# A change to a kernel

A Trainium2 kernel in raw Bass. Each change is traced through the code before it is run; then its result is given, and at the end why.

## The kernel

This version passes the check below. Parts that the changes do not touch are left out, as marked.

~~~python
import itertools
import math
from contextlib import ExitStack, contextmanager
import concourse.bass as bass
from concourse import mybir
ALU = mybir.AluOpType
ACT = mybir.ActivationFunctionType
AX_X = mybir.AxisListType.X
F32 = mybir.dt.float32
F32R = mybir.dt.float32r
F16 = mybir.dt.float16
BF16 = mybir.dt.bfloat16
# ... lines 13 to 25 left out
def row_parts(rows):
    whole = rows - rows % 16
    return ((0, whole), (whole, rows))
# ... lines 29 to 50 left out
def wait_item(eng, sem, step, ago=0):
# ... lines 52 to 60 left out
class Kernel:
    def __init__(self, nc, x, src):
        self.nc = nc
        self.N, self.D = x.shape
        self.P = divisor(self.N)
        self.T = self.N // self.P
# ... lines 67 to 70 left out
    def sb(self, name, shape, dt=F32):
        return self.ctx.enter_context(self.nc.sbuf_tensor(name, shape, dt))
    def sem(self, name):
        self.stage_sems.append(self.nc.alloc_semaphore(name))
        return self.stage_sems[-1]
    @contextmanager
    def stage(self, name):
        self.stage_sems = []
# ... lines 79 to 87 left out
def stage_front(k, ends, x_cols, w, w_turned, atts, x_sb, gat, a_src_rows, log_rows):
    nc, P, T, N, E, H = k.nc, k.P, k.T, k.N, k.E, k.H
    G, R, W, RING, SUMS = k.groups, k.reach, k.span, 40, 3
# ... lines 91 to 94 left out
    cols = slice(k.pad_left, k.pad_left + k.chunks)
    K, M = w.shape[0] // 128, w.shape[1]
    CH = M // H
# ... lines 98 to 115 left out
    with k.stage("stage_front") as ctx:
        def sb(what, shape, dt=F32):
            return ctx.enter_context(nc.sbuf_tensor(f"{what}_fr", shape, dt))
# ... lines 119 to 139 left out
        att = sb("att", [CH, 2, H])
# ... lines 141 to 150 left out
        turned = [k.sem(f"turned{i}_fr") for i in range(2)]
# ... lines 152 to 161 left out
        block = ctx.enter_context(nc.Block("front"))
# ... lines 163 to 225 left out
        def _(pool):
            pool.memset(k.ident[:], 0.0).then_inc(zeroed, 1)
            pool.memset(att_blocks[:], 0.0).then_inc(att_zeroed, 1)
            pool.iota(group_base[:], [[k.P, k.groups]], base=0, channel_multiplier=0,
                      allow_small_or_imprecise_dtypes=True).then_inc(based, 1)
            pool.iota(k.node_row[:], [[1, N]], base=0, channel_multiplier=0,
                      allow_small_or_imprecise_dtypes=True).then_inc(based, 1)
            pool.wait_ge(zeroed, 1)
            pool.affine_select(out=k.ident[:], in_=k.ident[:], compare_op=ALU.not_equal, fill=1.0,
                               base=0, pattern=[[-1, 128]], channel_multiplier=1).then_inc(ident_made, 1)
            pool.memset(k.ones[:], 1.0).then_inc(ident_made, 1)
            pool.memset(k.ones_row[:], 1.0).then_inc(ident_made, 1)
# ... lines 238 to 513 left out
def stage_count_all(k):
    nc, P, T, N = k.nc, k.P, k.T, k.N
    name = "count_all"
    R = divisor(k.chunks, 8)
    groups = k.chunks // R
    batches = [(R * b // 3, R * (b + 1) // 3) for b in range(3)]
    with k.stage("stage_count_all") as ctx:
# ... lines 521 to 528 left out
        block = ctx.enter_context(nc.Block(name))
# ... lines 530 to 532 left out
        def _(dve):
            dve.sem_inc(hot_free, R)
            with dve.Fori(0, T) as t:
                with dve.Fori(0, groups) as g:
                    for r in range(R):
                        c = k.pad_left + g * R + r
                        dve.wait_ge(hot_free, (t * groups + g) * R + r + 1)
                        dve.tensor_scalar(src_hot[:, r], k.node_row[0:P, :], k.end_cols[:, 0, bass.ds(c, 1)], None,
                                          ALU.is_equal).then_inc(src_ready, 1)
        @block.tensor
        def _(pe):
            def group(t, slot, g, first, last):
                for r in range(R):
                    pe.wait_ge(src_ready, (t * groups + g) * R + r + 1)
                    pe.wait_ge(dst_ready, (t * groups + g) * R + r + 1)
                    for a, n in pieces(N):
                        product = pe.matmul(sums(slot, a, n), dst_hot[:, r], src_hot[:, r, a:a + n],
                                            start=first and r == 0, stop=last and r == R - 1)
                    product.then_inc(hot_free, 1)
            def tile(t, slot):
                pe.wait_ge(sums_free, t + 1)
                group(t, slot, 0, True, False)
                with pe.Fori(1, groups - 1) as g:
                    group(t, slot, g, False, False)
                group(t, slot, groups - 1, False, True)
            with pe.Fori(0, T // 2) as i:
                tile(i * 2, 0)
                tile(i * 2 + 1, 1)
        @block.scalar
        def _(act):
            act.sem_inc(sums_free, 2)
            def group(t, g):
                done = (t * groups + g) * R
                for b in range(len(batches) + 1):
                    if b < len(batches):
                        lo, hi = batches[b]
                        for r in range(lo, hi):
                            act.activation(distance[:, r], k.node_row[0:P, bass.ds(t * P, P)], ACT.Abs,
                                           bias=k.minus_targets[:, bass.ds(k.pad_left + g * R + r, 1)]).then_inc(distance_done, 1)
# ... lines 572 to 597 left out
    nc, P, T, N = k.nc, k.P, k.T, k.N
# ... lines 599 to 613 left out
        block = ctx.enter_context(nc.Block("logs"))
# ... lines 615 to 617 left out
        def _(sp):
            sp.wait_ge(rows_done, T)
            for t in range(T):
                own = slice(t * P, (t + 1) * P)
                sp.dma_start(log_rows[own, own], plain_diag[:, t]).then_inc(diag_stored, 16)
            sp.wait_ge(diag_stored, 16 * T)
        @block.gpsimd
        def _(pool):
            pool.memset(least[:], LEAST_COUNT).then_inc(least_set, 1)
            pool.sem_inc(tile_done, 2)
            with pool.Fori(0, T // 2) as i:
                for slot in range(2):
                    t = i * 2 + slot
                    pool.wait_ge(tile_done, t + 1)
                    pool.tensor_tensor(loop_counts[:, slot], diag(t), k.ident[0:P, 0:P], ALU.add).then_inc(loops_added, 1)
        @block.scalar
        def _(act):
            act.preload_act_table_set(EXP_LN)
            act.wait_ge(least_set, 1)
            def step(s):
                wait_item(act, rows_done, s, ago=2)
                act.activation(logs[:, s.slot], k.log_counts[:, s.item, :], ACT.Ln, bias=least[:])
                act.wait_ge(tile_done, s.item + 1)
                wait_item(act, loops_added, s)
                act.activation(loop_logs[:, s.slot], loop_counts[:, s.slot], ACT.Ln, bias=least[:]).then_inc(logs_ready, 1)
            run_steps(act, T, 0, step)
        @block.vector
        def _(dve):
            def step(s):
                last = s.back(2)
                if last.live():
                    wait_item(dve, rows_done, last)
                    dve.tensor_tensor(diag(last.item), loop_logs[:, last.slot], loop_fence[:, last.slot], ALU.min
                                      ).then_inc(tile_done, 1)
                if s.live():
                    dve.tensor_scalar(fence[:, s.slot], k.log_counts[:, s.item, :], -0.5, -2 * NO_EDGE, ALU.add, ALU.mult)
                m = s.back(1)
                if m.live():
                    wait_item(dve, fences_ready, m)
                    wait_item(dve, logs_ready, m)
                    block_at = bass.ds(m.item * P, P)
                    dve.tensor_tensor(plain_diag[:, m.item, :], logs[:, m.slot, block_at], fence[:, m.slot, block_at], ALU.min)
                    dve.tensor_tensor(k.log_counts[:, m.item, :], logs[:, m.slot], fence[:, m.slot], ALU.min
                                      ).then_inc(rows_done, 1)
                if s.live():
                    wait_item(dve, loops_added, s)
                    dve.tensor_scalar(loop_fence[:, s.slot], loop_counts[:, s.slot], -0.5, -2 * NO_EDGE, ALU.add, ALU.mult
                                      ).then_inc(fences_ready, 1)
            run_steps(dve, T, 2, step)
class GatBuffers:
    def __init__(self, k, ctx, hidden):
        nc, P, T, N, D, H = k.nc, k.P, k.T, k.N, k.D, k.H
        self.nc, self.hidden = nc, hidden
        self.gap1 = ctx.enter_context(nc.sbuf_tensor("a_dst_gap1", [P, T, H], F32))
        self.spread = [nc.alloc_semaphore(f"a_spread{i}") for i in range(2)]
# ... lines 673 to 675 left out
        places = [nc.sbuf_base + (-nc.sbuf_base) % 32]
# ... lines 677 to 681 left out
        self.moments, self.inverse = k.early_moments, k.early_inverse
        self.h1 = self.at("h1", [128, 2, T, BANK], F32, self.HIDDEN)
        self.rows = self.at("rows1", [P, T, hidden], F32, self.ROWS)
        self.pair = self.at("a_pair", [128, 2, 2, N], F32, self.PAIR)
# ... lines 686 to 690 left out
    def at(self, name, shape, dt, place):
        return self.nc.alloc_sbuf_tensor_at(name, shape, dt, offset=place)
def stage_gat(k, gat, w2, bias1, atts, bias2, x, a_src_rows, log_rows, turned_w, next_w, next_source):
    nc, P, T, N, D, H = k.nc, k.P, k.T, k.N, k.D, k.H
# ... lines 695 to 703 left out
    A = gat.EARLY
# ... lines 705 to 708 left out
    CH = (gat.hidden // H, w2.shape[1] // H)
    with k.stage("stage_gat") as ctx:
        def sb(what, shape, dt=F32):
            return ctx.enter_context(nc.sbuf_tensor(f"{what}_gat", shape, dt))
# ... lines 713 to 734 left out
        neg_max, sums, sums_safe, inverse = (sb(what, [P, T]) for what in ("neg_max", "sums", "sums_safe", "inverse"))
# ... lines 736 to 761 left out
        block = ctx.enter_context(nc.Block("gat"))
# ... lines 763 to 772 left out
        def turned(u):
# ... lines 774 to 831 left out
        def _(pe):
# ... lines 833 to 880 left out
            def spread(j):
# ... lines 882 to 912 left out
        def _(act):
# ... lines 914 to 926 left out
            def save_out(u):
# ... lines 928 to 930 left out
                cols = slice(head * CH[layer], (head + 1) * CH[layer])
# ... lines 932 to 1026 left out
        def _(dve):
# ... lines 1028 to 1052 left out
            def invert(u):
                t = place(u)[2]
                dve.wait_ge(sum_safe, u + 1)
                dve.reciprocal(inverse[:, t:t + 1], sums_safe[:, t:t + 1]).then_inc(inverted, 1)
# ... lines 1057 to 1145 left out
class LayerBuffers:
    def __init__(self, k, ctx, gat, base, hidden):
        nc, P, T, N, D, H = k.nc, k.P, k.T, k.N, k.D, k.H
        C, W, CH = D // 128, 2 * P, D // H
# ... lines 1150 to 1160 left out
        self.wq = self.q_first + 8 * H * W
# ... lines 1162 to 1171 left out
    def at(self, name, shape, dt, place):
        return self.nc.alloc_sbuf_tensor_at(name, shape, dt, offset=place)
# ... lines 1174 to 1182 left out
def stage_qkv(k, places, x, x_cols, sources, weights, ready, loaded, bq, q_rows, q_first, k_halves, v_rows, logs, log_rows,
              gat, x_rows):
    nc, P, T, N, D, H = k.nc, k.P, k.T, k.N, k.D, k.H
    C, CH = D // 128, D // H
    W, CHUNKS = 2 * P, T // 2
    SCALE = float(CH) ** -0.5
    closing = k.layer == 0
    A = gat.EARLY
    LATE = range(A, T)
    with k.stage(f"stage_qkv{k.layer}") as ctx:
        def sb(what, shape, dt=F32):
            return ctx.enter_context(nc.sbuf_tensor(f"{what}_qkv{k.layer}", shape, dt))
        def at(what, shape, dt, place):
            return places.at(f"{what}_qkv{k.layer}", shape, dt, place)
# ... lines 1197 to 1200 left out
        bias, scaled_bias = sb("bias", [128, C]), sb("scaled_bias", [128, C])
# ... lines 1202 to 1206 left out
        k.q_stored = nc.alloc_semaphore(f"q_stored{k.layer}")
# ... lines 1208 to 1211 left out
        if closing:
            e = at("e", [P, 2, D], F32, places.e)
            neg_max, sums, shift, logs_of = (sb(what, [P, T]) for what in ("neg_max", "sums", "shift", "logs_of"))
            stats, moments = sb("stats", [P, T - A, 6]), sb("moments", [P, T - A, 2])
            spread, deviation, inverse = (sb(what, [P, T - A]) for what in ("spread", "deviation", "inverse"))
            max_done, exp_done, logs_done, shift_done, added, stats_done, moments_done, spread_done, deviation_done, \
                inverse_done, normed, turned, cols_saved, rows_stored = (
# ... lines 1219 to 1221 left out
        block = ctx.enter_context(nc.Block(f"qkv{k.layer}"))
# ... lines 1223 to 1236 left out
        def nodes(s):
            return slice(s * W, (s + 1) * W)
# ... lines 1239 to 1241 left out
        def _(sp):
            for j in range(loaded, 3):
                for c in range(C):
                    sp.dma_start(weights[j][0][:, c], sources[j][c * 128:(c + 1) * 128, :]).then_inc(w_loaded[j][c], 16)
# ... lines 1246 to 1251 left out
            def store_rows(t):
                sp.wait_ge(normed, t + 1)
# ... lines 1254 to 1292 left out
            sp.dma_start(x_cols.rearrange("(c p) n -> p c n", p=128), x[:]).then_inc(x_stored, 16)
# ... lines 1294 to 1304 left out
        def _(pe):
            def turn(t):
                pe.wait_ge(normed, t + 1)
# ... lines 1308 to 1311 left out
                block_t.then_inc(turned, 1)
# ... lines 1313 to 1361 left out
        def _(act):
            def cut_x(s):
# ... lines 1364 to 1367 left out
                for c in range(C if s == 0 else 0):
                    act.copy(x_high[:, 0, c], x[:, c, nodes(0)]).then_inc(high_done, 1)
                if s > 0:
                    act.copy(x_high[:, s % 2], x[:, :, nodes(s)]).then_inc(high_done, C)
# ... lines 1372 to 1400 left out
            def save_cols(t):
                act.wait_ge(turned, t + 1)
# ... lines 1403 to 1412 left out
            def deviate():
                act.wait_ge(spread_done, 1)
                act.activation(deviation[:], spread[:], ACT.Sqrt).then_inc(deviation_done, 1)
# ... lines 1416 to 1461 left out
        def _(dve):
# ... lines 1463 to 1471 left out
            def lower_w(j):
                rows, high, low = weights[j]
                for c in range(C):
                    dve.wait_ge(w_high_done, (j - ready) * C + c + 1)
                    dve.tensor_tensor(low[:, c], rows[:, c], high[:, c].bitcast(F32), ALU.subtract).then_inc(w_low_done, 1)
            def scale_bias():
                dve.wait_ge(bias_loaded, 16)
                dve.tensor_scalar(scaled_bias[:], bias[:], SCALE, None, ALU.mult).then_inc(bias_scaled, 1)
# ... lines 1480 to 1487 left out
            def cut_q(s):
                dve.wait_ge(q_high_done, s + 1)
                dve.tensor_tensor(q_out[:, 1], q[:], q_out[:, 0].bitcast(F32), ALU.subtract).then_inc(q_low_done, 1)
            def top(t):
                dve.tensor_reduce(neg_max[:, t:t + 1], gat.g[:, t], AX_X, ALU.max, negate=True).then_inc(max_done, 1)
            def add(t):
                dve.scalar_tensor_tensor(gat.y[:, t], gat.g[:, t], shift[:, t:t + 1], gat.y[:, t], ALU.add, ALU.add).then_inc(added, 1)
            def measure(t):
                dve.wait_ge(added, t - A + 1)
                dve.bn_stats(stats[:, t - A], gat.y[:, t]).then_inc(stats_done, 1)
            def measure_late():
                dve.wait_ge(logs_done, 1)
                dve.wait_ge(max_done, len(LATE))
                dve.tensor_tensor(shift[:, A:T], neg_max[:, A:T], logs_of[:, A:T], ALU.subtract).then_inc(shift_done, 1)
                dve.wait_ge(shift_done, 1)
# ... lines 1503 to 1507 left out
                dve.wait_ge(stats_done, len(LATE))
                for i in range(len(LATE)):
                    dve.bn_aggr(moments[:, i], stats[:, i]).then_inc(moments_done, 1)
                dve.wait_ge(moments_done, len(LATE))
                dve.tensor_scalar(spread[:], moments[:, :, 1], EPS, None, ALU.add).then_inc(spread_done, 1)
            def invert():
                dve.wait_ge(deviation_done, 1)
                dve.reciprocal(inverse[:], deviation[:]).then_inc(inverse_done, 1)
                dve.wait_ge(inverse_done, 1)
            def normalise(t):
                if t < A:
                    mean, scale = gat.moments[:, t, 0:1], gat.inverse[:, t:t + 1]
                else:
                    mean, scale = moments[:, t - A, 0:1], inverse[:, t - A:t - A + 1]
                dve.tensor_scalar(gat.y[:, t], gat.y[:, t], mean, scale, ALU.subtract, ALU.mult).then_inc(normed, 1)
# ... lines 1523 to 1562 left out
def stage_attend(k, places, q_rows, q_first, k_halves, v_rows, logs, log_rows, weights, sources, att, x_rows, ln_b, x_biased):
    nc, P, T, N, D, H = k.nc, k.P, k.T, k.N, k.D, k.H
    CH = D // H
    W = 2 * P
# ... lines 1567 to 1572 left out
    COLUMNS = 16
    CUTS = ((0, 4), (4, 7), (7, 10))
    PIECES = len(CUTS)
    RING = 4
    biased = k.layer == 0
    with k.stage("stage_attend") as ctx:
        def sb(what, shape, dt=F32):
            return ctx.enter_context(nc.sbuf_tensor(f"{what}_att{k.layer}", shape, dt))
        def at(what, shape, dt, place):
            return places.at(f"{what}_att{k.layer}", shape, dt, place)
# ... lines 1583 to 1585 left out
        neg_max, sums, sums_safe, inverse = (sb(what, [P, COLUMNS]) for what in ("neg_max", "sums", "sums_safe", "inverse"))
# ... lines 1587 to 1589 left out
        k.stage_sems.append(k.q_stored)
# ... lines 1591 to 1600 left out
        block = ctx.enter_context(nc.Block(f"attend{k.layer}"))
        scores = k.psum[0:P, 0:N]
        def turned(u, j):
# ... lines 1604 to 1612 left out
        def _(sp):
# ... lines 1614 to 1624 left out
            def load_x(i):
# ... lines 1626 to 1629 left out
                for a, b in row_parts(P):
                    sp.dma_start(x_biased[i * P + a:i * P + b, :], x_tile[a:b]).then_inc(x_stored, 16)
            for r in range(T // 2):
                if r > 0:
                    load_q(r)
                if biased and r == 0:
                    sp.dma_start(bias_rows[:], ln_b.rearrange("(o d) -> o d", o=1).to_broadcast([P, D])).then_inc(bias_loaded, 16)
# ... lines 1637 to 1647 left out
        def _(pool):
            if biased:
                pool.wait_ge(bias_loaded, 16)
            for i in range(T if biased else 0):
                pool.wait_ge(x_loaded, 32 * (i + 1))
                pool.tensor_tensor(x_tile[:], x_tile[:], bias_rows[:], ALU.add).then_inc(x_added, 1)
        @block.tensor
        def _(pe):
# ... lines 1656 to 1667 left out
            def turn(u):
                pe.wait_ge(divided, u + 1)
                for j, (lo, hi) in enumerate(CUTS):
                    if u * PIECES + j >= RING:
                        pe.wait_ge(piece_saved, u * PIECES + j - RING + 1)
# ... lines 1673 to 1703 left out
        def _(act):
            act.preload_act_table_set(EXP_LN)
            def exponential(u):
                act.wait_ge(masked, u + 1)
                act.activation(probs[:, u % SLOTS], probs[:, u % SLOTS], ACT.Exp, scale=-1.0,
                               bias=neg_max[:, column(u)], accum_out=sums[:, column(u)]).then_inc(exp_done, 1)
            def save_turned(u):
                if u >= TURNED:
                    act.wait_ge(summed, (u - TURNED) // 2 + 1)
                for j, (lo, hi) in enumerate(CUTS):
                    act.wait_ge(piece_turned, u * PIECES + j + 1)
                    act.copy(probs_t[:, u % TURNED, lo:hi].rearrange("p c n -> p (c n)"), turned(u, j)).then_inc(piece_saved, 1)
            def save_att(p):
                t = tile_of(2 * p)
                act.wait_ge(summed, p + 1)
                act.copy(att[:, p % (H // 2), t * P:(t + 1) * P], out_bank).then_inc(att_saved, 1)
            def cut_w(i):
                rows, high, _, a, b = cuts[i]
                if i == 0:
                    act.wait_ge(rows_loaded, 16 * len(weights))
# ... lines 1724 to 1742 left out
        def _(dve):
            def mask(u):
                t = tile_of(u)
                if t >= KEPT and u % H == 0:
                    dve.wait_ge(logs_loaded[t % KEPT], 32 * (t // KEPT))
                dve.wait_ge(scored, u + 1)
                if u >= SLOTS:
                    dve.wait_ge(piece_turned, (u - SLOTS + 1) * PIECES)
                dve.tensor_tensor_reduce(probs[:, u % SLOTS], scores, logs[:, t % KEPT],
                                         -1.0, -FLOOR, ALU.add, ALU.min, neg_max[:, column(u)]).then_inc(masked, 1)
            def safe(u):
                dve.wait_ge(exp_done, u + 1)
                dve.tensor_scalar(sums_safe[:, column(u)], sums[:, column(u)], TINY, None, ALU.add).then_inc(sum_safe, 1)
            def divide(u):
                dve.wait_ge(sum_safe, u + 1)
                dve.reciprocal(inverse[:, column(u)], sums_safe[:, column(u)]).then_inc(inverted, 1)
                dve.wait_ge(inverted, u + 1)
                dve.tensor_scalar(probs[:, u % SLOTS], probs[:, u % SLOTS], inverse[:, column(u)], None, ALU.mult
                                  ).then_inc(divided, 1)
            def lower_w(i):
                rows, high, low, a, b = cuts[i]
                dve.wait_ge(w_high_done, i + 1)
                dve.tensor_tensor(low[:, a:b], rows[:, a:b], high[:, a:b].bitcast(F32), ALU.subtract).then_inc(w_low_done, 1)
            mask(0)
            for u in range(UNITS):
                if u + 1 < UNITS:
                    mask(u + 1)
                safe(u)
# ... lines 1771 to 1777 stand in the diff
    FIRST = (0, CHUNKS)
    with k.stage("stage_tail") as ctx:
        def sb(what, shape, dt=F32):
            return ctx.enter_context(nc.sbuf_tensor(f"{what}_tl{k.layer}", shape, dt))
        def at(what, shape, dt, place):
            return places.at(f"{what}_tl{k.layer}", shape, dt, place)
        wo, w1, w2 = ((high, low) for _, high, low in weights)
        in_high, in_low = (at(f"in_{half}", [128, 2, C, W], F32R, places.in_high + 8 * C * W * i) for i, half in enumerate(("high", "low")))
        f_place = places.in_high + 16 * C * W
        f = at("f", [128, F, W], F32, f_place + 16 * F * W)
        f_high, f_low = (at(f"f_{half}", [128, 2, F, W], F32R, f_place + 8 * F * W * i) for i, half in enumerate(("high", "low")))
        next_loaded = [k.sem(f"next_loaded{j}_tl{k.layer}") for j in range(len(next_weights))]
        next_high_done, next_low_done = k.sem(f"next_high_done_tl{k.layer}"), k.sem(f"next_low_done_tl{k.layer}")
        bias_o, bias1, bias2 = sb("bias_o", [128, C]), sb("bias1", [128, F]), sb("bias2", [128, C])
# ... lines 1792 to 1799 stand in the diff
                k.sem(f"{what}_tl{k.layer}") for what in (
                    "bias_loaded", "gains_loaded", "high_done",
                    "low_done", "summed", "added", "measured", "moments_done", "spread_done", "deviation_done",
                    "inverse_done", "scale_done", "moved_done", "shift_done", "first_normed", "normed", "f_summed", "f_saved",
                    "f_high_done", "f_low_done"))
        x_loaded = [k.sem(f"x_loaded{i}_tl{k.layer}") for i in range(CHUNKS)]
        block = ctx.enter_context(nc.Block(f"tail{k.layer}"))
        def nodes(s):
            return slice(s % CHUNKS * W, (s % CHUNKS + 1) * W)
        def result(c):
            return k.psum[:, c * BANK:c * BANK + W]
        def hidden(s, c):
            at = (4 + s % 2) * BANK + c * W
            return k.psum[:, at:at + W]
        @block.sync
        def _(sp):
            sp.dma_start(bias_o[:], bo.rearrange("(c p) -> p c", p=128), allow_slow_non_contiguous=True).then_inc(bias_loaded, 16)
            for i in range(CHUNKS):
                sp.dma_start(y[:, :, nodes(i)], x_cols.rearrange("(c p) n -> p c n", p=128)[:, :, nodes(i)]).then_inc(x_loaded[i], 16)
            for v, w in ((bias1, b1), (bias2, b2)):
                sp.dma_start(v[:], w.rearrange("(c p) -> p c", p=128), allow_slow_non_contiguous=True).then_inc(gains_loaded, 16)
            for i, pair in enumerate(norms):
                for v, w in zip((gain, beta), pair):
                    sp.dma_start(v[:, i], w.rearrange("(c p) -> p c", p=128), allow_slow_non_contiguous=True
# ... lines 1824 to 1829 stand in the diff
        def _(pe):
            def project(s):
                if s not in FIRST:
                    pe.wait_ge(low_done, (s + 1) * C)
                for o in range(C):
                    if s >= 1:
                        pe.wait_ge(added, (s - 1) * C + o + 1)
# ... lines 1837 to 1856 left out
            def narrow(s):
                pe.wait_ge(f_low_done, s - CHUNKS + 1)
                for o in range(C):
                    pe.wait_ge(added, (s - 1) * C + o + 1)
# ... lines 1861 to 1873 left out
        def _(act):
            def cut(s):
# ... lines 1876 to 1883 left out
                if s > CHUNKS:
                    act.wait_ge(normed, s - CHUNKS)
                source = att if s < CHUNKS else y
                for c in range(C if s in FIRST else 0):
                    if s == CHUNKS:
                        act.wait_ge(first_normed, c + 1)
                    act.copy(in_high[:, s % 2, c], source[:, c, nodes(s)]).then_inc(high_done, 1)
                if s not in FIRST:
                    act.copy(in_high[:, s % 2], source[:, :, nodes(s)]).then_inc(high_done, C)
            def deviate(i):
                act.wait_ge(spread_done, i + 1)
                act.activation(deviation[:, i], spread[:, i], ACT.Sqrt).then_inc(deviation_done, 1)
# ... lines 1896 to 1907 left out
            def cut_next(c):
                rows, high, _ = next_weights[0]
# ... lines 1910 to 1914 left out
            act.preload_act_table_set("sqrt_and_others")
            for s in range(2, CHUNKS):
                cut(s)
            for c in range(C if next_weights else 0):
                cut_next(c)
            deviate(0)
            act.wait_ge(gains_loaded, 96)
            cut(CHUNKS)
            for s in range(CHUNKS, 2 * CHUNKS):
                if s + 1 < 2 * CHUNKS:
# ... lines 1925 to 1932 stand in the diff
            pool.wait_ge(shift_done, 1)
            for s in range(CHUNKS + 1, 2 * CHUNKS):
                for c in range(C):
                    made = pool.tensor_scalar(y[:, c, nodes(s)], y[:, c, nodes(s)], scale[:, 0, c:c + 1], shift[:, 0, c:c + 1],
                                              ALU.mult, ALU.add)
                made.then_inc(normed, 1)
        @block.vector
        def _(dve):
            def cut(s):
                source = att if s < CHUNKS else y
                for c in range(C if s in FIRST else 0):
                    dve.wait_ge(high_done, s * C + c + 1)
                    dve.tensor_tensor(in_low[:, s % 2, c], source[:, c, nodes(s)], in_high[:, s % 2, c].bitcast(F32), ALU.subtract
                                      ).then_inc(low_done, 1)
                if s not in FIRST:
                    dve.wait_ge(high_done, (s + 1) * C)
                    dve.tensor_tensor(in_low[:, s % 2], source[:, :, nodes(s)], in_high[:, s % 2].bitcast(F32), ALU.subtract
                                      ).then_inc(low_done, C)
            def add(s, c, bias):
# ... lines 1952 to 1954 left out
                cols = y[:, c, nodes(s)]
                dve.scalar_tensor_tensor(cols, result(c), bias[:, c:c + 1], cols, ALU.add, ALU.add).then_inc(added, 1)
            def measure(s, c):
                dve.wait_ge(added, s * C + c + 1)
                dve.bn_stats(stats[:, s // CHUNKS, c, s % CHUNKS, :], y[:, c, nodes(s)]).then_inc(measured, 1)
# ... lines 1960 to 1965 left out
            def norm(i):
# ... lines 1967 to 1969 left out
                done.then_inc(moments_done, 1)
                dve.wait_ge(moments_done, i + 1)
                dve.tensor_scalar(spread[:, i], moments[:, i, :, 1], EPS, None, ALU.add).then_inc(spread_done, 1)
                dve.wait_ge(deviation_done, i + 1)
                dve.reciprocal(inverse[:, i], deviation[:, i]).then_inc(inverse_done, 1)
                dve.wait_ge(inverse_done, i + 1)
                if i == 0:
                    dve.wait_ge(gains_loaded, 96)
                dve.tensor_tensor(scale[:, i], inverse[:, i], gain[:, i], ALU.mult).then_inc(scale_done, 1)
                dve.wait_ge(scale_done, i + 1)
                dve.tensor_tensor(moved[:, i], moments[:, i, :, 0], scale[:, i], ALU.mult).then_inc(moved_done, 1)
                dve.wait_ge(moved_done, i + 1)
                dve.tensor_tensor(shift[:, i], beta[:, i], moved[:, i], ALU.subtract).then_inc(shift_done, 1)
                dve.wait_ge(shift_done, i + 1)
            def lower_f(s):
                dve.wait_ge(f_high_done, s - CHUNKS + 1)
                dve.tensor_tensor(f_low[:, s % 2], f[:], f_high[:, s % 2].bitcast(F32), ALU.subtract).then_inc(f_low_done, 1)
            def lower_next(c):
                rows, high, low = next_weights[0]
                dve.wait_ge(next_high_done, c + 1)
                dve.tensor_tensor(low[:, c], rows[:, c], high[:, c].bitcast(F32), ALU.subtract).then_inc(next_low_done, 1)
# ... lines 1991 to 1993 left out
            for s in range(CHUNKS):
# ... lines 1995 to 1997 left out
                elif next_weights and s == CHUNKS - 2:
                    lower_next(0)
            norm(0)
            for c in range(C):
                dve.tensor_scalar(y[:, c, nodes(0)], y[:, c, nodes(0)], scale[:, 0, c:c + 1], shift[:, 0, c:c + 1],
                                  ALU.mult, ALU.add).then_inc(first_normed, 1)
            cut(CHUNKS)
            cut(CHUNKS + 1)
            for s in range(CHUNKS, 2 * CHUNKS):
                lower_f(s)
                if s + 2 < 2 * CHUNKS:
                    cut(s + 2)
                if s > CHUNKS:
                    gather(s - 1, bias2)
                if next_weights and s < CHUNKS + C - 1:
# ... lines 2013 to 2041 stand in the diff
        def tiles(i):
# ... lines 2043 to 2058 stand in the diff
                    sp.dma_start(out[t * P + a:t * P + b, :], z[a:b, t, :]).then_inc(out_stored, 16)
            sp.wait_ge(out_stored, 32 * T)
# ... lines 2061 to 2068 stand in the diff
            for t in range(T):
# ... lines 2070 to 2092 stand in the diff
                dve.wait_ge(stats_done, done["stats"])
                for t in tiles(i):
                    dve.bn_aggr(moments[:, r, t], stats[:, r, t]).then_inc(moments_done, 1)
                done["moments"] += 2
                dve.wait_ge(moments_done, done["moments"])
                dve.tensor_scalar(pair(spread, r, i), moments[:, r, 2 * i:2 * i + 2, 1], EPS, None, ALU.add
                                  ).then_inc(spread_done[r], 1)
            def invert(r, i):
                dve.wait_ge(deviation_done[r], i + 1)
                dve.reciprocal(pair(inverse, r, i), pair(deviation, r, i)).then_inc(inverse_done[r], 1)
            def measure_first(i):
                for t in tiles(i):
                    dve.wait_ge(turned, t + 1)
# ... lines 2106 to 2144 stand in the diff
    P, T, N, D, H = k.P, k.T, k.N, k.D, k.H
    with k.ctx:
        k.psum = k.ctx.enter_context(nc.psum_tensor("banks", [128, 8 * BANK], F32))
        k.ident = k.sb("ident", [128, 128])
        k.ones = k.sb("ones", [128, 1])
        k.edges_found = k.sb("edges_found", [1, 1], I32)
# ... lines 2151 to 2155 left out
        feature_cols = k.sb("feature_cols", [128, D // 128, N])
# ... lines 2157 to 2162 left out
        x_cols = k.dram("x_cols", [D, N])
        x_biased = k.dram("x_biased", [N, D])
        with ExitStack() as gat_ctx:
            gat = GatBuffers(k, gat_ctx, hidden)
            with ExitStack() as edge_ctx:
# ... lines 2168 to 2178 left out
                k.minus_targets = edge_ctx.enter_context(nc.sbuf_tensor("minus_targets", [P, k.chunk_cols], F32))
                k.end_cols = edge_ctx.enter_context(nc.sbuf_tensor("end_cols", [P, 2, k.chunk_cols], F32))
                stage_front(k, a["ends_by_place"], a["x_by_feature"], a["L0_gnn_W1"],
                            a["L0_gnn_W1_by_output"], (a["L0_gnn_att_src1_by_channel"], a["L0_gnn_att_dst1_by_channel"]),
                            feature_cols, gat, a_src_rows, log_rows)
# ... lines 2184 to 2190 left out
            w = {name: a[f"L1_gnn_{name}"] for name in ("Wq", "Wk", "Wv", "Wo", "W1", "W2", "bq", "bo", "b1", "b2",
                                                        "g1", "beta1", "g2", "beta2")}
            next_w = (gat.at("wk0_rows", [128, D // 128, D], F32, gat.HIDDEN + 4 * D * D // 128),
                      gat.at("wk0_high", [128, D // 128, D], F32R, gat.HIDDEN),
                      gat.at("wk0_low", [128, D // 128, D], F32R, gat.HIDDEN + 4 * D * D // 128))
            stage_gat(k, gat, a["L0_gnn_W2"], a["L0_gnn_b1"], (a["L0_gnn_att_src2"], a["L0_gnn_att_dst2"]), a["L0_gnn_b2"],
                      a["x"], a_src_rows, log_rows, feature_place, next_w, w["Wk"][0].rearrange("(c p) o -> p c o", p=128))
        logs_ctx.close()
        C, CH = D // 128, D // H
# ... lines 2200 to 2205 stand in the diff
                       for name, place in (("wk", places.wk), ("wq", places.wq), ("wv", places.wv))] for layer in range(layers)]
            for layer in range(layers):
                k.layer = layer
                sources = [[w[name][i] for name in ("Wk", "Wq", "Wv")] for i in range(layer, min(layer + 2, layers))]
                k_halves = places.at(f"k_halves{layer}", [2 * CH, H, N], F32R, places.k_halves)
                v_rows = places.at(f"v_rows{layer}", [P, T, D], F32, places.v_rows)
                y = places.at(f"logs_or_y{layer}", [128, C, N], F32, places.y)
                logs = y[0:P]
                q_first = places.at(f"q_first{layer}", [2 * CH, H, 2, 2 * P], F32R, places.q_first)
                stage_qkv(k, places, feature_cols, x_cols, sources[0], inputs[layer], 1, 3 if layer else 1,
                          w["bq"][layer], q_rows, q_first, k_halves, v_rows, logs, log_rows, gat, x_rows)
                weights = [places.halves(f"{name}{layer}", ins, outs, place) for name, ins, outs, place in (
                    ("wo", C, D, places.wo), ("w1", C, F * 128, places.w1), ("w2", F, D, places.w2))]
                stage_attend(k, places, q_rows, q_first, k_halves, v_rows, logs, log_rows, weights,
                             [w[name][layer].rearrange("(c p) o -> p c o", p=128) for name in ("Wo", "W1", "W2")],
# ... lines 2221 to 2228 stand in the diff
TURNED = tuple(f"L1_gnn_{name}" for name in ("Wq", "Wk", "Wv", "Wo", "W1", "W2"))
def kernel(**inputs):
    import numpy as np
    import concourse.bacc as bacc
    from concourse.bass_utils import run_bass_kernel_spmd
    nc = bacc.Bacc("TRN2", target_bir_lowering=False, num_devices=1)
    arrays, args = {}, {}
    for name in INPUTS:
        array = np.asarray(inputs[name])
# ... lines 2238 to 2242 left out
    places = divisor(inputs["x"].shape[0])
    for name, array in (("ends_by_place", np.stack([np.asarray(inputs[v]).reshape(-1, places).T for v in ("src", "dst")], 1)),
# ... lines 2245 to 2255 left out
~~~

## The check

Each version is built for the chip and then run in the instruction-level simulator with its race detector on. The run must end, and the outputs must be finite and agree with the reference within bounds. A version can fail by a data race, a semaphore race, a deadlock, NaN or inf, wrong values, a read of memory that it has not written, or a refusal by the build. The simulator fills memory that was never written with NaN and refuses most reads of bytes that still belong to an earlier tile. The race detector takes semaphore waits and drains, with what follows from them, as order. Queue order serves between TensorE's matmuls and transposes, except in the row-tile case below; on another engine it does not order a compute instruction's write after an earlier compute instruction's read, whatever the distance. It also counts as data races, when nothing orders them, two engines on one PSUM bank and 32-partition quadrant, reads included; two matmuls from different row tiles of one tiling mode into one bank and quadrant; and two Pool instructions in which different Q7 cores both read or both write the same 16 partitions, the cores being counted from each operand's start partition. A wait on an engine's compute instruction covers its earlier compute instructions. Most reads of SBUF or PSUM bytes last written under another tensor's name are refused, padding included.

## Change 1, to the kernel above

~~~diff
--- before.py
+++ after.py
@@ -1771,7 +1771,8 @@
                 divide(u)
                 if u - 8 in range(CUT_AT, CUT_AT + 4 * len(cuts), 4):
                     lower_w((u - 8 - CUT_AT) // 4)
-def stage_tail(k, places, att, x_cols, weights, bo, b1, b2, norms, y, out, next_weights, next_sources):
+def stage_tail(k, places, att, x_cols, weights, bo, b1, b2, norms, y, out, next_weights, next_sources, x_biased,
+               ln_g):
     nc, P, T, N, D = k.nc, k.P, k.T, k.N, k.D
     C, F = D // 128, b1.shape[0] // 128
     W, CHUNKS = 2 * P, T // 2
@@ -1792,8 +1793,14 @@
         gain, beta = sb("gain", [128, 2, C]), sb("beta", [128, 2, C])
         stats = sb("stats", [128, 2, C, CHUNKS, 6])
         moments = sb("moments", [128, 2, C, 2])
-        spread, deviation, inverse, scale, moved, shift = (
-            sb(what, [128, 2, C]) for what in ("spread", "deviation", "inverse", "scale", "moved", "shift"))
+        spread, deviation, inverse, moved = (sb(what, [128, 2, C]) for what in ("spread", "deviation", "inverse", "moved"))
+        scale, shift = k.norm_scale, k.norm_shift
+        closing = not next_weights
+        if closing:
+            k.x1 = at("x1", [P, T, D], F32, places.wq)
+            k.ln_gain = at("ln_gain", [128, D], F32, places.wq + 4 * T * D)
+            k.ln_gain_loaded = nc.alloc_semaphore("ln_gain_loaded")
+            k.x1_loaded = [nc.alloc_semaphore(f"x1_loaded{i}") for i in range(CHUNKS)]
         bias_loaded, gains_loaded, high_done, low_done, summed, added, \
             measured, moments_done, spread_done, deviation_done, inverse_done, scale_done, moved_done, shift_done, \
             first_normed, normed, f_summed, f_saved, f_high_done, f_low_done = (
@@ -1824,6 +1831,12 @@
                                  ).then_inc(gains_loaded, 16)
             for j, ((rows, _, _), source) in enumerate(zip(next_weights, next_sources)):
                 sp.dma_start(rows[:], source.rearrange("(c p) o -> p c o", p=128)).then_inc(next_loaded[j], 16)
+            if closing:
+                sp.dma_start(k.ln_gain[:], ln_g.rearrange("(o d) -> o d", o=1).to_broadcast([128, D])).then_inc(k.ln_gain_loaded, 16)
+                for i in range(CHUNKS):
+                    for a, b in row_parts(P):
+                        sp.dma_start(k.x1[a:b, 2 * i:2 * i + 2],
+                                     x_biased.rearrange("(t p) d -> p t d", p=P)[a:b, 2 * i:2 * i + 2]).then_inc(k.x1_loaded[i], 16)
             for loaded in next_loaded:
                 sp.wait_ge(loaded, 16)
         @block.tensor
@@ -1925,8 +1938,9 @@
                     cut(s + 1)
                 bend(s)
             deviate(1)
-            act.wait_ge(shift_done, 2)
-            for c in range(C // 2, C):
+            if not closing:
+                act.wait_ge(shift_done, 2)
+            for c in range(C // 2, 0 if closing else C):
                 act.activation(out[:, c], y[:, c], ACT.Identity, bias=shift[:, 1, c:c + 1], scale=scale[:, 1, c:c + 1])
         @block.gpsimd
         def _(pool):
@@ -2013,29 +2027,31 @@
                     lower_next(s - CHUNKS + 1)
             gather(2 * CHUNKS - 1, bias2)
             norm(1)
-            for c in range(C // 2):
+            for c in range(0 if closing else C // 2):
                 dve.tensor_scalar(out[:, c], y[:, c], scale[:, 1, c:c + 1], shift[:, 1, c:c + 1], ALU.mult, ALU.add)
-def stage_final(k, cols, ln_g, x_biased, out):
+def stage_final(k, cols, y, out):
     nc, P, T, N, D = k.nc, k.P, k.T, k.N, k.D
     C = D // 128
+    W = 2 * P
     GROUPS = T // 2
     RING = 8
     with k.stage("stage_final") as ctx:
         def sb(what, shape, dt=F32):
             return ctx.enter_context(nc.sbuf_tensor(f"{what}_fin", shape, dt))
-        z, x1 = sb("z", [P, T, D]), sb("x1", [P, T, D])
-        g_all = sb("g", [128, D])
-        g = g_all[0:P]
+        z, x1, g = sb("z", [P, T, D]), k.x1, k.ln_gain[0:P]
         stats, moments = sb("stats", [P, 2, T, 6]), sb("moments", [P, 2, T, 2])
         spread, deviation, inverse = (sb(what, [P, 2, T]) for what in ("spread", "deviation", "inverse"))
-        g_loaded, turned, gained, added, stats_done, moments_done, out_stored = (
-            k.sem(f"{what}_fin") for what in ("g_loaded", "turned", "gained", "added", "stats_done", "moments_done",
-                                              "out_stored"))
+        scaled, scaled_pool, turned, applied, gained, added, stats_done, moments_done, out_stored = (
+            k.sem(f"{what}_fin") for what in ("scaled", "scaled_pool", "turned", "applied", "gained", "added", "stats_done",
+                                              "moments_done", "out_stored"))
         spread_done, deviation_done, inverse_done = ([k.sem(f"{what}{r}_fin") for r in range(2)]
                                                      for what in ("spread_done", "deviation_done", "inverse_done"))
-        centre = sb("centre", [P, T])
-        centred, normed = k.sem("centred_fin"), k.sem("normed_fin")
-        x1_loaded = [k.sem(f"x1_loaded{i}_fin") for i in range(GROUPS)]
+        centre = sb("centre", [P, 2, T])
+        centred, normed = [k.sem(f"centred{r}_fin") for r in range(2)], k.sem("normed_fin")
+        last_gained = k.sem("last_gained_fin")
+        LAST = GROUPS - 1
+        k.stage_sems.append(k.ln_gain_loaded)
+        k.stage_sems.extend(k.x1_loaded)
         block = ctx.enter_context(nc.Block("final"))
         def z_bank(t):
             return k.psum[0:P, t % RING * BANK:(t % RING + 1) * BANK]
@@ -2043,16 +2059,10 @@
             return range(2 * i, 2 * i + 2)
         def pair(v, r, i):
             return v[:, r, 2 * i:2 * i + 2]
+        def nodes(i):
+            return slice(i * W, (i + 1) * W)
         @block.sync
         def _(sp):
-            def load(i):
-                for a, b in row_parts(P):
-                    sp.dma_start(x1[a:b, 2 * i:2 * i + 2], x_biased.rearrange("(t p) d -> p t d", p=P)[a:b, 2 * i:2 * i + 2]
-                                 ).then_inc(x1_loaded[i], 16)
-            sp.dma_start(g_all[:], ln_g.rearrange("(o d) -> o d", o=1).to_broadcast([128, D])).then_inc(g_loaded, 16)
-            load(0)
-            for i in range(1, GROUPS):
-                load(i)
             for t in range(T):
                 sp.wait_ge(normed, t + 1)
                 for a, b in row_parts(P):
@@ -2061,8 +2071,11 @@
         @block.tensor
         def _(pe):
             def turn(t):
+                pe.wait_ge(scaled, (t // 2 + 2) * C // 2)
+                if t >= 2:
+                    pe.wait_ge(scaled_pool, t // 2 * C // 2)
                 if t >= RING:
-                    pe.wait_ge(gained, t - RING + 1)
+                    pe.wait_ge(applied, t - RING + 1)
                 for c in range(C):
                     block_t = pe.transpose(z_bank(t)[:, c * 128:(c + 1) * 128], cols[:, c, t * P:(t + 1) * P], k.ident[:])
                 block_t.then_inc(turned, 1)
@@ -2070,23 +2083,55 @@
                 turn(t)
         @block.scalar
         def _(act):
-            act.preload_act_table_set("sqrt_and_others")
+            def scale_cols(i):
+                for c in range(C // 2, C):
+                    act.activation(cols[:, c, nodes(i)], y[:, c, nodes(i)], ACT.Identity, bias=k.norm_shift[:, 1, c:c + 1],
+                                   scale=k.norm_scale[:, 1, c:c + 1]).then_inc(scaled, 1)
             def deviate(r, i):
                 act.wait_ge(spread_done[r], i + 1)
                 act.activation(pair(deviation, r, i), pair(spread, r, i), ACT.Sqrt).then_inc(deviation_done[r], 1)
+            def apply(i):
+                act.wait_ge(centred[0], i + 1)
+                for t in tiles(i):
+                    act.activation(z[:, t], z_bank(t), ACT.Identity, bias=centre[:, 0, t:t + 1], scale=inverse[:, 0, t:t + 1]
+                                   ).then_inc(applied, 1)
             def normalise(i):
-                act.wait_ge(centred, i + 1)
+                act.wait_ge(centred[1], i + 1)
                 for t in tiles(i):
-                    act.activation(z[:, t], z[:, t], ACT.Identity, bias=centre[:, t:t + 1], scale=inverse[:, 1, t:t + 1]
+                    act.activation(z[:, t], z[:, t], ACT.Identity, bias=centre[:, 1, t:t + 1], scale=inverse[:, 1, t:t + 1]
                                    ).then_inc(normed, 1)
+            scale_cols(0)
+            scale_cols(1)
             deviate(0, 0)
-            for i in range(GROUPS):
+            for i in range(GROUPS + 1):
                 if i + 1 < GROUPS:
                     deviate(0, i + 1)
+                if i < LAST:
+                    apply(i)
+                if i >= 2:
+                    normalise(i - 2)
+                if i + 2 < GROUPS:
+                    scale_cols(i + 2)
                 if i >= 1:
-                    normalise(i - 1)
-                deviate(1, i)
-            normalise(GROUPS - 1)
+                    deviate(1, i - 1)
+            normalise(LAST)
+        @block.gpsimd
+        def _(pool):
+            def scale_cols(i):
+                for c in range(C // 2):
+                    pool.tensor_scalar(cols[:, c, nodes(i)], y[:, c, nodes(i)], k.norm_scale[:, 1, c:c + 1],
+                                       k.norm_shift[:, 1, c:c + 1], ALU.mult, ALU.add).then_inc(scaled_pool, 1)
+            def gain(t):
+                pool.wait_ge(applied, t + 1)
+                pool.tensor_tensor(z[:, t], z[:, t], g, ALU.mult).then_inc(gained, 1)
+            scale_cols(1)
+            scale_cols(2)
+            pool.wait_ge(k.ln_gain_loaded, 16)
+            for i in range(LAST):
+                for t in tiles(i):
+                    gain(t)
+                if i + 3 < GROUPS:
+                    scale_cols(i + 3)
         @block.vector
         def _(dve):
             def spread_out(r, i):
@@ -2106,39 +2151,53 @@
                     dve.bn_stats(stats[:, 0, t, :], z_bank(t)).then_inc(stats_done, 1)
                 done["stats"] += 2
                 spread_out(0, i)
-            def gain(i):
-                invert(0, i)
-                if i == 0:
-                    dve.wait_ge(g_loaded, 16)
-                for t in tiles(i):
-                    dve.scalar_tensor_tensor(z[:, t], z_bank(t), moments[:, 0, t, 0:1], g, ALU.subtract, ALU.mult
-                                             ).then_inc(gained, 1)
-                dve.wait_ge(inverse_done[0], i + 1)
+            def centres(r, i):
+                invert(r, i)
+                dve.wait_ge(inverse_done[r], i + 1)
+                dve.scalar_tensor_tensor(centre[:, r, 2 * i:2 * i + 2], moments[:, r, 2 * i:2 * i + 2, 0], -1.0,
+                                         pair(inverse, r, i), ALU.mult, ALU.mult).then_inc(centred[r], 1)
+            def settle(i):
+                dve.wait_ge(k.x1_loaded[i], 32)
                 for t in tiles(i):
                     dve.wait_ge(gained, t + 1)
-                    if t % 2 == 0:
-                        dve.wait_ge(x1_loaded[i], 32)
+                    dve.tensor_tensor(z[:, t], z[:, t], x1[:, t], ALU.add).then_inc(added, 1)
+                measure_second(i)
+            def settle_last():
+                dve.wait_ge(k.ln_gain_loaded, 16)
+                invert(0, LAST)
+                for t in tiles(LAST):
+                    dve.scalar_tensor_tensor(z[:, t], z_bank(t), moments[:, 0, t, 0:1], g, ALU.subtract, ALU.mult
+                                             ).then_inc(last_gained, 1)
+                dve.wait_ge(inverse_done[0], GROUPS)
+                dve.wait_ge(k.x1_loaded[LAST], 32)
+                for t in tiles(LAST):
+                    dve.wait_ge(last_gained, t - 2 * LAST + 1)
                     dve.scalar_tensor_tensor(z[:, t], z[:, t], inverse[:, 0, t:t + 1], x1[:, t], ALU.mult, ALU.add
                                              ).then_inc(added, 1)
+                measure_second(LAST)
+            def measure_second(i):
                 for t in tiles(i):
                     dve.wait_ge(added, t + 1)
                     dve.bn_stats(stats[:, 1, t, :], z[:, t]).then_inc(stats_done, 1)
                 done["stats"] += 2
                 spread_out(1, i)
-            def centres(i):
-                invert(1, i)
-                dve.wait_ge(inverse_done[1], i + 1)
-                dve.scalar_tensor_tensor(centre[:, 2 * i:2 * i + 2], moments[:, 1, 2 * i:2 * i + 2, 0], -1.0,
-                                         pair(inverse, 1, i), ALU.mult, ALU.mult).then_inc(centred, 1)
             done = {"stats": 0, "moments": 0}
+            for c in range(C // 2):
+                dve.tensor_scalar(cols[:, c, nodes(0)], y[:, c, nodes(0)], k.norm_scale[:, 1, c:c + 1],
+                                  k.norm_shift[:, 1, c:c + 1], ALU.mult, ALU.add).then_inc(scaled, 1)
             measure_first(0)
             for i in range(GROUPS):
-                if i + 1 < GROUPS:
+                if i < LAST:
                     measure_first(i + 1)
+                if i >= 2:
+                    centres(1, i - 2)
+                if i < LAST:
+                    centres(0, i)
                 if i >= 1:
-                    centres(i - 1)
-                gain(i)
-            centres(GROUPS - 1)
+                    settle(i - 1)
+            settle_last()
+            centres(1, LAST - 1)
+            centres(1, LAST)
 def build(nc, **a):
     src, dst, x = a["src"], a["dst"], a["x"]
     k = Kernel(nc, x, src)
@@ -2200,6 +2259,7 @@
         F = w["b1"].shape[1] // 128
         layers = w["Wq"].shape[0]
         q_rows = k.dram("q_rows", [T // 2, CH, H, 2, 2 * P])
+        k.norm_scale, k.norm_shift = k.sb("norm_scale", [128, 2, D // 128]), k.sb("norm_shift", [128, 2, D // 128])
         with ExitStack() as ctx:
             places = LayerBuffers(k, ctx, gat, nc.sbuf_base + (-nc.sbuf_base) % 32, F * 128)
             inputs = [[next_w if (layer, name) == (0, "wk") else places.halves(f"{name}{layer}", C, D, place)
@@ -2221,8 +2281,8 @@
                              feature_cols, x_rows, a["L1_gnn_ln_b"], x_biased)
                 stage_tail(k, places, feature_cols, x_cols, weights, w["bo"][layer], w["b1"][layer], w["b2"][layer],
                            ((w["g1"][layer], w["beta1"][layer]), (w["g2"][layer], w["beta2"][layer])), y, feature_cols,
-                           inputs[layer + 1] if layer + 1 < layers else (), sources[-1])
-        stage_final(k, feature_cols, a["L1_gnn_ln_g"], x_biased, a["out"])
+                           inputs[layer + 1] if layer + 1 < layers else (), sources[-1], x_biased, a["L1_gnn_ln_g"])
+        stage_final(k, feature_cols, y, a["out"])
 INPUTS = ("x", "src", "dst") + tuple(f"L0_gnn_{name}" for name in (
     "W1", "att_src1", "att_dst1", "b1", "W2", "att_src2", "att_dst2", "b2")) + tuple(f"L1_gnn_{name}" for name in (
         "Wq", "bq", "Wk", "Wv", "Wo", "bo", "W1", "b1", "W2", "b2", "g1", "beta1", "g2", "beta2", "ln_g", "ln_b"))
~~~

### Trace

1. Hunks in diff order.
 - `stage_tail` takes `x_biased` and `ln_g`.
 - `scale` and `shift` become `k.norm_scale` and `k.norm_shift`. If `closing`, `x1` and `ln_gain` are placed at `places.wq`, with unstaged semaphores.
 - SP in the tail issues the gain and x1 loads.
 - The last scaling of `out` on ACT and DVE is dropped when closing.
 - `stage_final` receives `y`. It gets new semaphores `scaled`, `scaled_pool`, `applied`, `last_gained` and two `centred`, and `centre` grows.
 - The final-stage SP loads are removed.
 - PE `turn` waits on `scaled`, `scaled_pool` and `applied`.
 - ACT gains `scale_cols` and `apply`. Pool gains `scale_cols` and `gain`.
 - DVE gains the group 0 scaling, `centres(r, i)`, `settle` and `settle_last`.
 - `build` allocates the norm tensors and changes the calls.

2. Sizes. `CUTS` ends at 10 and `row_parts` splits P off a multiple of 16. T = 10, P = 125, W = 250 and GROUPS = 5 fit, with LAST = 4. D is not printed. C = 4 is taken for numbers, and the formulas are kept in C.

3. Norm tensors. Who writes `k.norm_scale[:, 1]` before the final stage? Closing `norm(1)` runs `tensor_tensor(scale[:, 1], ...)` and the matching `shift`, then `dve.wait_ge(shift_done, i + 1)`. The names agree. The tail-to-final crossing was already relied on for `feature_cols`, whose last writes carried no semaphore. The block's exit code is not printed. The two tensors add 64 bytes per partition at C = 4. How `LayerBuffers` tolerates that shift against the gat places is in left-out lines.

4. x1 and gain loads. Are they awaited? DVE runs `wait_ge(k.x1_loaded[i], 32)` in `settle`, and two `row_parts` DMAs give 16 + 16 = 32. Pool waits `ln_gain_loaded` at 16 before its first `gain`, and DVE waits it in `settle_last`. The Trainium skill's DMA page says only the full increment means all data landed, and these waits ask for the full amount. The semaphores join the final stage's list through `stage_sems`, as `q_stored` does in attend.

5. Placement. Does x1, 4·T·D bytes at `places.wq`, meet live tail weights, or does the new `z` meet `y` once `ctx` closes? The offsets stand in lines 1150 to 1171, which are left out, so this remains unsettled.

6. Operands. Pool's `tensor_scalar` has SBUF tensors and [128,1] SBUF scalars, and its `gain` reads z and g in SBUF. The PSUM bank is read only by ACT and DVE, so Pool never touches PSUM. `centres` reads two small tensors from partition 0.

7. Now the `scaled` count. Writers of `cols` for group 0: DVE writes c = 0, 1 with `.then_inc(scaled, 1)`, and ACT `scale_cols(0)` writes c = 2, 3, also with `.then_inc(scaled, 1)`. PE at t = 0 waits `(t // 2 + 2) * C // 2` = 2·4//2 = 4. The intended sum is DVE 2 + ACT 2 = 4. Can anything else supply 4?

8. ACT's stream begins `scale_cols(0)`, `scale_cols(1)`, `deviate(0, 0)`. Between the two scale calls there is no wait. `scale_cols(1)` writes c = 2, 3 of group 1 and increments the same `scaled` twice. ACT alone therefore reaches 2 + 2 = 4 before its first wait, with DVE's two increments still missing. For C = 2 the same holds: the wait is 2 and ACT alone gives 1 + 1. PE would then transpose `cols[:, 0, 0:125]` and `cols[:, 1, 0:125]`, which DVE has not necessarily written. PE has no other wait at t = 0: `scaled_pool` is guarded by `t >= 2` and `applied` by `t >= RING`. DVE and ACT have no wait between them there, so different increments can meet this wait. The read of DVE's columns is unordered as well.

9. Do later trips share it? At t = 2 the wait is 3·4//2 = 6. ACT can supply only 4 until `scale_cols(2)`, which follows `deviate(0, 0)` and `apply(0)`, both dependent on DVE. So 6 requires DVE's 2, and the wait is exact. At t = 8 the wait is 12 = DVE 2 + ACT 10, every increment. Only group 0 is loose. The t = 1 wait repeats 4, with the same hole.

10. `scaled_pool`: at t = 2 the wait is 1·4//2 = 2, at t = 4 it is 4 and at t = 8 it is 8. Pool's order is groups 1, 2, 3, 4 and it alone increments, so each count names its group.

11. Hang? DVE `measure_first(0)` needs turned 2, and PE gets scaled 4. DVE at i = 0 measures group 1, which needs scaled 6 and pool 2, both available before any cyclic wait. `centres(0, 0)` needs `deviate(0, 0)`. ACT `apply(0)` then frees `scale_cols(2)`. DVE at i = 1 needs scaled 8, which follows. A middle trip, i = 2: ACT `normalise(0)` waits `centred[1]` 1, DVE `centres(1, 0)` needs `deviate(1, 0)`, which ACT issued at i = 1. At the end, i = 4: ACT runs `normalise(2)` and `deviate(1, 3)`. At i = 5 `normalise(3)` waits for DVE `centres(1, 3)` after `settle_last`, whose inputs are ready, and then `deviate(1, 4)` serves `centres(1, 4)`. No cycle appears.

12. PSUM reuse. t = 8 takes bank 0 after `applied` ≥ 1. ACT's apply follows `centred[0]`, which follows DVE's bn_stats through the moments, so both readers of bank 0 are finished. Bank 1 at t = 9 is alike.

13. z handoffs. ACT writes it and increments `applied`, Pool multiplies and increments `gained`, DVE adds and increments `added`, stats lead to `centred[1]`, ACT normalises, and SP stores after `normed`. `gained` reaches 8 for t < 8, and groups 0 to 3 ask at most 8. Arithmetic: (bank·inv − mean·inv)·g + x1 equals the former result.

14. Weighing. The counted fault lies at the first PE wait of the final stage, where one semaphore is raised by two unordered engines and ACT's surplus can replace DVE's share. Values would probably still come out right on a typical schedule, since DVE has only two operations ahead of it. The detector, though, should object to a wait that different increments can meet. The same fault could be reported as a data race on `cols`, which ranks second. Unseen placement ranks third. The forecast is a semaphore race on `scaled`.

Verdict before the run: it fails with a semaphore race (chance of passing: 8 in 100).

### Result

The version failed with a semaphore race.

~~~text
SemaphoreRace: PE (I-22949) waits for semaphore $103 scaled_fin >= 4, which can be met by Activation (I-23010) (incremented it to 1), DVE (I-23096) (incremented it to 2), Activation (I-23011) (incremented it to 3), DVE (I-23097) (incremented it to 4) and also by Activation (I-23010) (incremented it to 1), Activation (I-23011) (incremented it to 3), Activation (I-23012) (incremented it to 5), Activation (I-23013) (incremented it to 6): on hardware the wait may pass after either.
~~~

## Trying a fix

Step 8 found this fault: PE's wait for `scaled_fin` >= 4 passes on Activation I-23010 to I-23013 alone, leaving out DVE I-23096 and I-23097. A repair needs a count per engine; a semaphore raised by DVE only supplies it and keeps the split of work.

~~~diff
--- before.py
+++ after.py
@@ -2050,4 +2050,5 @@
         centred, normed = [k.sem(f"centred{r}_fin") for r in range(2)], k.sem("normed_fin")
         last_gained = k.sem("last_gained_fin")
+        scaled_first = k.sem("scaled_first_fin")
         LAST = GROUPS - 1
         k.stage_sems.append(k.ln_gain_loaded)
@@ -2072,6 +2073,8 @@
         def _(pe):
             def turn(t):
-                pe.wait_ge(scaled, (t // 2 + 2) * C // 2)
-                if t >= 2:
+                pe.wait_ge(scaled, (t // 2 + 1) * C // 2)
+                if t < 2:
+                    pe.wait_ge(scaled_first, C // 2)
+                else:
                     pe.wait_ge(scaled_pool, t // 2 * C // 2)
                 if t >= RING:
@@ -2185,5 +2188,5 @@
             for c in range(C // 2):
                 dve.tensor_scalar(cols[:, c, nodes(0)], y[:, c, nodes(0)], k.norm_scale[:, 1, c:c + 1],
-                                  k.norm_shift[:, 1, c:c + 1], ALU.mult, ALU.add).then_inc(scaled, 1)
+                                  k.norm_shift[:, 1, c:c + 1], ALU.mult, ALU.add).then_inc(scaled_first, 1)
             measure_first(0)
             for i in range(GROUPS):
~~~

`scaled` is now raised by ACT alone, C // 2 per group in group order, so (t // 2 + 1) * C // 2 names the groups up to that of t. `scaled_first` reaches C // 2 only through DVE. No wait cycle is added, since both engines scale group 0 before they wait. One more semaphore is taken. The larger risk is the unprinted placement of `x1`, `y` and `z`, which the first fault may have hidden. Chance of passing: 77 in 100.

The patched version passed the check.

The pass confirms that counting ACT's and DVE's increments apart cures the fault; the version was not run on a chip. ACT and DVE still scale group 0 side by side, so the patch gives up one semaphore and no overlap. The try's "A repair needs a count per engine" is too strong: ACT could instead wait for `turned` before `scale_cols(1)`, which orders its surplus after PE's first wait; that version was not run. The placement doubt rested on left-out lines, and the checker raised no objection to it.

## Why change 1 failed

A surplus increment is safe for a wait if it is ordered after that wait or after the increments the wait counted. ACT's `scale_cols(1)` had neither order. Before the change the tail wrote `out`, and its block likely ended before PE's first turn.

The Trainium skill's overview says engines run in parallel and synchronise only through semaphores, so a chip could have read stale columns (not run).

The trace in hindsight. Steps 8 and 9 decide the case and hold: the waits are 4, 6, 8 and 12 at t = 0, 2, 4 and 8, and group 0 alone is loose. Step 2 took C = 4, which the message's threshold confirms; T = 10 and P = 125 stay inferred. Steps 3 and 5 rested on left-out lines for the block exit and the placement at `places.wq`. The patched version keeps both and passed, so under the checker those doubts close, along with the hang and bank-reuse questions of steps 11 and 12. Step 5 errs in calling all of lines 1150 to 1171 left out: line 1161, `self.wq = self.q_first + 8 * H * W`, is printed, though the value of `self.q_first` is not, so the offset stays unknown. Step 14's "Values would probably still come out right" is an estimate that no run shows.

To carry over. When a change lets two engines increment one semaphore, count for each wait how far either engine can run ahead alone. If its surplus can replace the other's share, the wait does not prove the other's writes.
